# A change to a kernel

A Trainium2 kernel in raw Bass. Each change is traced through the code before it is run; then its result is given, and at the end why.

## The inputs

From the reference program:

~~~python
kernel_name = 'mk_hybrid_d1_jaxref_r8_f1d7cb'
~~~

The reference program's inputs, by name, type and shape:

~~~text
L0_attn_a_hidden_states: float32 [1, 2048, 256]
L0_attn_a_Wq: float32 [256, 384]
L0_attn_a_Wk: float32 [256, 384]
L0_attn_a_Wv: float32 [256, 384]
L0_attn_a_Wa: float32 [256, 6]
L0_attn_a_Wb: float32 [256, 6]
L0_attn_a_Wg: float32 [256, 384]
L0_attn_a_Wo: float32 [384, 256]
L0_attn_a_conv_q: float32 [384, 4]
L0_attn_a_conv_k: float32 [384, 4]
L0_attn_a_conv_v: float32 [384, 4]
L0_attn_a_rms_w: float32 [64]
L0_attn_b_Wq: float32 [256, 256]
L0_attn_b_Wkv: float32 [256, 64]
L0_attn_b_Wk: float32 [64, 256]
L0_attn_b_Wv: float32 [64, 256]
L0_attn_b_Wo: float32 [256, 256]
L0_ffn_gate_up_proj: float32 [8, 352, 256]
L0_ffn_down_proj: float32 [8, 256, 176]
L0_ffn_router_w: float32 [8, 256]
~~~

## The kernel

This version passes the check below. Parts that the changes do not touch are left out, as marked.

~~~python
from contextlib import ExitStack
import numpy as np
import concourse.bass as bass
from concourse import mybir
P = 128
F32 = mybir.dt.float32
F32R = mybir.dt.float32r
BF16 = mybir.dt.bfloat16
I32 = mybir.dt.int32
U32 = mybir.dt.uint32
ALU = mybir.AluOpType
ACT = mybir.ActivationFunctionType
AX = mybir.AxisListType
T, D = 2048, 256
KD = D // P
CH = 512
NCH = T // CH
TPC = CH // P
PAD = 4
EPS = 1e-5
HA, HV, TAPS = 6, 64, 4
# ... lines 22 to 25 left out
SLOT_TILES = 23
HB, HD = 16, 16
LAT = 64
PERSIST = 16
WIN = PERSIST + 2 * P
HG = HB // 2
STK = 3 * HD
# ... lines 33 to 37 left out
def before(it, k=1, n=1):
    return it * n + k
def build(nc, t, out):
    ctx = ExitStack()
    with ctx:
        def sb(name, shape, dt=F32):
            return ctx.enter_context(nc.sbuf_tensor(name, shape, dt))
        def sem(name):
            return ctx.enter_context(nc.semaphore(name))
# ... lines 47 to 51 left out
        xTh = sb("xTh", [P, KD, PAD + T], F32R)
        xTl = sb("xTl", [P, KD, PAD + T], F32R)
        xn = sb("xn", [P, T // P, D])
        stats = sb("stats", [P, TPC, 6])
        meanvar = sb("meanvar", [P, TPC, 2])
        rstd = sb("rstd", [P, TPC])
        vareps = sb("vareps", [P, TPC])
        minus_half = sb("minus_half", [P, 32])
        ident = sb("ident_sb", [P, P])
        bank = [ctx.enter_context(nc.psum_tensor(f"bank{i}", [P, 2, CH], F32)) for i in range(4)]
# ... lines 62 to 67 left out
        class Tail:
            def __init__(self, ph, base=0):
                self.turn0 = 0
                self.base = base
                self.y_ready = early_sem(f"y_ready{ph}")
                self.x_new = early_sem(f"x_new{ph}")
                self.stat_ready = early_sem(f"stat{ph}")
                self.mv_ready = early_sem(f"mv{ph}")
                self.vareps_ready = early_sem(f"vareps{ph}")
                self.rstd_ready = early_sem(f"rstd{ph}")
                self.xn_ready = early_sem(f"xn{ph}")
                self.xT_ready = early_sem(f"xT{ph}")
                self.xh_ready = early_sem(f"xh{ph}")
                self.xl_ready = early_sem(f"xl{ph}")
# ... lines 82 to 112 left out
        def tail_pe(pe, tl, it):
            pe.wait_ge(tl.xn_ready, now(it + tl.turn0, TPC, TPC))
            for k in range(KD):
                for i in range(TPC):
                    last = pe.transpose(psY[:, k, i * P:(i + 1) * P], xn[:, it * TPC + i, k * P:(k + 1) * P], ident[:])
# ... lines 118 to 178 left out
        recurrence(nc, ctx, rec_ctx, rec_wts, x, xn, xTh, xTl, yT, psY, bank, tl, credit, tail_stats_dve, tail_xn_dve, tail_split_dve,
                   tail_pool, tail_pe, tail_act, early_sem, ident, minus_half, m)
        nc.clear_and_free_semaphores(early_sems)
        nc.all_engine_barrier()
        ffn_sems = {}
# ... lines 184 to 191 stand in the diff
def recurrence_weights(nc, ctx, prep, t, sem):
    def sb(name, shape, dt=F32):
        return ctx.enter_context(nc.sbuf_tensor(name, shape, dt))
    wfh, wfl = sb("wfh", [P, KD, TAPS, 2 * P], F32R), sb("wfl", [P, KD, TAPS, 2 * P], F32R)
    wvh, wvl = sb("wvh", [P, KD, VT * P], F32R), sb("wvl", [P, KD, VT * P], F32R)
    wgh, wgl = sb("wgh", [P, KD, GT * P], F32R), sb("wgl", [P, KD, GT * P], F32R)
    woh, wol = sb("woh", [P, GT, D], F32R), sb("wol", [P, GT, D], F32R)
# ... lines 199 to 205 left out
    def pb(name, shape, dt=F32):
        return prep.enter_context(nc.sbuf_tensor(name, shape, dt))
# ... lines 208 to 229 left out
    def load(sp):
        for dst, src in loads:
            sp.dma_start(dst, src).then_inc(a_in, 16)
# ... lines 233 to 245 left out
        for h, l, raw in ((wvh, wvl, wv_raw), (wabh, wabl, wab_raw)):
# ... lines 247 to 265 left out
        for h, l, raw in ((wgh, wgl, wg_raw), (woh, wol, wo_raw)):
# ... lines 267 to 270 left out
def recurrence(nc, octx, ctx, wts, x, xn, xTh, xTl, yT, psY, bank, tl, credit, tail_stats_dve, tail_xn_dve, tail_split_dve,
               tail_pool, tail_pe, tail_act, osem, ident, minus_half, m):
    wfh, wfl, wvh, wvl, wgh, wgl, woh, wol, wabh, wabl, sel, selr, headsum, convv, rmsw, sscale = wts
    with ctx:
        def sb(name, shape, dt=F32):
            return ctx.enter_context(nc.sbuf_tensor(name, shape, dt))
        sem = osem
# ... lines 278 to 328 left out
        with nc.Block() as block:
            @block.tensor
            def _(pe):
                credit(pe, (vg_ready, NVG), (f_ready, 1), (ab_ready, 1), (beta_ready, 1), (alpha_ready, 1),
                       (ss_ready, 1), (rT_ready, 1), (rb_ready, 1), (tl.y_ready, 1), (tl.xT_ready, 1))
                def angles(it, u):
# ... lines 335 to 337 left out
                    for j in range(TAPS):
                        for k in range(KD):
                            cols = bass.ds(it * CH + PAD - TAPS + 1 + j, CH)
                            for wt, xx in ((wfh, xTh), (wfl, xTh), (wfh, xTl)):
                                last = pe.matmul(psV[:, u], wt[:, k, j, u * P:(u + 1) * P], xx[:, k, cols],
# ... lines 343 to 346 left out
                def project(it, dst, wh, wl, c0, c1):
                    n = 0
                    for k in range(KD):
                        cols = bass.ds(it * CH + PAD, CH)
                        for wt, xx in ((wh, xTh), (wl, xTh), (wh, xTl)):
                            last = pe.matmul(dst, wt[:, k, c0:c1], xx[:, k, cols],
# ... lines 353 to 369 left out
                def betas(it):
# ... lines 371 to 374 left out
                    for u in range(UNITS):
                        pe.matmul(psB[:, u], sel[:, 2 + u], sgh[:], start=True, stop=False)
                        last = pe.matmul(psB[:, u], sel[:, 2 + u], sgl[:], start=False, stop=True)
                    last.then_inc(beta_ready, 1)
                def alphas(it):
                    pe.wait_ge(o2_ready, before(it, GT, GT))
                    for u in range(UNITS):
                        pe.matmul(psF[:, u], sel[:, u], sgh[:], start=True, stop=False)
                        last = pe.matmul(psF[:, u], sel[:, u], sgl[:], start=False, stop=True)
                    last.then_inc(alpha_ready, 1)
                def squares(it):
                    for g in range(GT):
                        pe.wait_ge(sq_ready, now(it, g + 1, GT))
                        for i in range(TPC):
                            last = pe.matmul(psB[:, 0, i * HA:(i + 1) * HA], sq[:, g, i * P:(i + 1) * P],
# ... lines 390 to 392 left out
                def rms_transposed(it, ahead):
# ... lines 394 to 396 left out
                    for i in range(TPC):
                        last = pe.transpose(psB[0:HA, 1, i * P:(i + 1) * P], rms[:, i * HA:(i + 1) * HA], ident[:])
                    last.then_inc(rT_ready, 1)
                def rms_spread(it):
                    pe.wait_ge(rl_ready, now(it))
                    for u in range(UNITS):
                        pe.matmul(psF[:, u], selr[0:HA, u], rmsh[:], start=True, stop=False)
                        last = pe.matmul(psF[:, u], selr[0:HA, u], rmsl[:], start=False, stop=True)
# ... lines 405 to 506 left out
            def _(dve):
# ... lines 508 to 525 left out
                def taps(it, j):
                    for i in range(VT):
                        src = vraw[:, i, PAD - TAPS + 1 + j:PAD - TAPS + 1 + j + CH]
# ... lines 529 to 619 left out
class Routed:
    def __init__(self, nc, octx, t, sem):
        def sb(name, shape, dt=F32):
            return octx.enter_context(nc.sbuf_tensor("f_" + name, shape, dt))
# ... lines 624 to 651 left out
        self.small_in, self.w_in = sem("f_small_in"), sem("f_w_in")
# ... lines 653 to 656 left out
        self.y_out = [sem(f"f_y_out{i}") for i in range(YB)]
        self.got = [sem(f"f_got{i}") for i in range(GB)]
        self.mix_done, self.x_new = sem("f_mix"), sem("f_xnew")
        self.st_done, self.mv_done, self.ve_done, self.rstd_done = sem("f_st"), sem("f_mv"), sem("f_ve"), sem("f_rstd")
        self.xn_done, self.xT_done, self.xh_done, self.xl_done = sem("f_xn"), sem("f_xT"), sem("f_xh"), sem("f_xl")
    def load(self, sp, t):
        sp.dma_start(self.r_raw[:], t["wr"].rearrange("(k p) m -> p k m", p=P)).then_inc(self.small_in, 16)
        sp.dma_start(self.t_raw[:], t["tri"]).then_inc(self.small_in, 16)
        sp.dma_start(self.lower[:], t["lower"].broadcast_to([P, NE * NE])).then_inc(self.small_in, 16)
        sp.dma_start(self.tile_index[:], t["tile"]).then_inc(self.small_in, 16)
        for k in range(KD):
            sp.dma_start(self.gu[:, k], t["wgu"][k * P:(k + 1) * P]).then_inc(self.w_in, 16)
        sp.wait_ge(self.prep, 1)
        for h in range(2):
            sp.dma_start(self.xs[h].rearrange("(t p) d -> p t d", p=P),
                         self.zero[:].unsqueeze(1).broadcast_to([P, SLOT_TILES, D])).then_inc(self.filled, 16)
# ... lines 673 to 676 left out
    def prepare(self, dve):
        dve.wait_ge(self.small_in, 64)
        dve.tensor_copy(self.wr[:, :, 0], self.r_raw[:]).then_inc(self.prep, 1)
        dve.tensor_copy(self.tri[:], self.t_raw[:])
# ... lines 681 to 687 stand in the diff
NTH = T // P // 2
NU = 2 * NTH
NG = 2 * SLOT_TILES
TAKEN, RANKED, COPIED, EXPERTS_KNOWN, SLOTS_KNOWN, DIFF_KNOWN, SHARED = 2, 10, 12, 19, 29, 32, 35
def routed(turn, h, n):
    return (2 * turn + h) * SHARED + n
def tile_no(turn, j):
    return turn * NG + j
def unit_no(turn, c):
    return turn * NU + c
def uses(n, i, ring):
    return (n - 1 - i) // ring + 1 if n > i else 0
def pe_logits(pe, m, xTh, xTl, h, dst, skip=0):
    for i in range(NTH):
        cols = slice(skip + (h * NTH + i) * P, skip + (h * NTH + i + 1) * P)
        for k in range(KD):
            pe.matmul(dst[:, i * 2 * NE:(i + 1) * 2 * NE], xTh[:, k, cols], m.wr[:, k].rearrange("p a e -> p (a e)"),
                      start=k == 0, stop=True, skip_group_check=True)
            mm = pe.matmul(dst[:, i * 2 * NE:i * 2 * NE + NE], xTl[:, k, cols], m.wr[:, k, 0],
                           start=False, stop=True, skip_group_check=True)
    mm.then_inc(m.lg_ready, 1)
def pe_ranks(pe, m, turn, h, dst):
    pe.wait_ge(m.route, routed(turn, h, RANKED))
    chosen = m.both[:].rearrange("p e i -> p (e i)")
    pe.matmul(dst[:, 0:NE * NTH], m.tri[:], chosen, start=True, stop=True)
    pe.matmul(dst[:, NE * NTH:2 * NE * NTH], m.ones[:], chosen, start=True, stop=True).then_inc(m.pre_ready, 1)
class Routing:
    def __init__(self, dve, m, turn, h):
        self.dve, self.m, self.turn, self.h, self.n = dve, m, turn, h, 0
# ... lines 717 to 720 left out
    def take(self, src):
# ... lines 722 to 754 left out
    def experts(self):
        dve, m = self.dve, self.m
        self.step(dve.tensor_reduce(m.cnt[:], m.tot[:].rearrange("p (e i) -> p e i", e=NE), AX.X, ALU.add))
        self.step(dve.tensor_scalar(m.tiles_e[:], m.cnt[:], P / 2 - 0.5, 1.0 / P, ALU.add, ALU.mult))
        self.step(dve.tensor_scalar(m.tiles_e[:], m.tiles_e[:], MAGIC, -MAGIC, ALU.add, ALU.add))
        self.step(dve.tensor_tensor_scan(m.ends[:], m.ones8[:, 0:NE], m.tiles_e[:], 0.0, ALU.mult, ALU.add))
        self.step(dve.tensor_tensor(m.past[:], m.tile_index[:].unsqueeze(2).broadcast_to([1, SLOT_TILES, NE]),
                                    m.ends[0:1].unsqueeze(1).broadcast_to([1, SLOT_TILES, NE]), ALU.is_ge))
        self.step(dve.tensor_reduce(m.eidf[:], m.past[:], AX.X, ALU.add))
        self.step(dve.tensor_scalar(m.eid[:, self.h], m.eidf[:], NE - 1.0, 2.0 * FH, ALU.min, ALU.mult))
        assert self.n == EXPERTS_KNOWN
# ... lines 766 to 804 left out
def pool_gather(pool, m, back, turn, c):
    h, i, n = c // NTH, c % NTH, unit_no(turn, c)
    if i == 0:
        for r in range(YB):
            pool.wait_ge(m.y_out[r], 16 * uses(tile_no(turn, (h + 1) * SLOT_TILES), r, YB))
    if n >= GB:
        pool.wait_ge(m.x_new, n - GB + 1)
    for e in range(2):
        pool.indirect_dma_start(back[:, n % GB, e], None, m.ys[h],
                                bass.IndirectOffsetOnAxis(m.slots[:, h, e, i:i + 1], 0)).then_inc(m.got[n % GB], 16)
def pool_deviation(pool, m, vareps, meanvar, rstd, minus_half, c):
    pool.wait_ge(m.mv_done, c + 1)
    pool.tensor_scalar(vareps[:, 0:1], meanvar[:, 0, 1:2], EPS, None, ALU.add).then_inc(m.ve_done, 1)
    pool.wait_ge(m.ve_done, c + 1)
    pool.wait_ge(m.xn_done, c)
    pool.tensor_tensor(rstd[:, 0:1], vareps[:, 0:1], minus_half[:, 0:1], ALU.pow).then_inc(m.rstd_done, 1)
def dve_mix(dve, m, back, xblk, turn, c):
    n = unit_no(turn, c)
    dve.wait_ge(m.got[n % GB], 32 * (n // GB + 1))
    dve.scalar_tensor_tensor(xblk(c), back[:, n % GB, 0], m.share[:, 0, c:c + 1], xblk(c), ALU.mult, ALU.add)\
       .then_inc(m.mix_done, 1)
    dve.wait_ge(m.mix_done, n + 1)
    dve.scalar_tensor_tensor(xblk(c), back[:, n % GB, 1], m.share[:, 1, c:c + 1], xblk(c), ALU.mult, ALU.add)\
       .then_inc(m.x_new, 1)
def dve_unit_stats(dve, m, stats, meanvar, xblk, c):
    dve.wait_ge(m.x_new, c + 1)
    dve.bn_stats(stats[:, 0, :], xblk(c)).then_inc(m.st_done, 1)
    dve.wait_ge(m.st_done, c + 1)
    if c > 0:
        dve.wait_ge(m.rstd_done, c)
    dve.bn_aggr(meanvar[:, 0, :], stats[:, 0, :]).then_inc(m.mv_done, 1)
def dve_unit_norm(dve, m, xn, meanvar, rstd, xblk, c):
    dve.wait_ge(m.rstd_done, c + 1)
    dve.tensor_scalar(xn[:, c], xblk(c), meanvar[:, 0, 0:1], rstd[:, 0:1], ALU.subtract, ALU.mult).then_inc(m.xn_done, 1)
def pe_unit_transposed(pe, m, xn, ident, psZ, c, users=1):
    pe.wait_ge(m.xn_done, c + 1)
    if c >= users:
        pe.wait_ge(m.xl_done, c - users + 1)
    for k in range(KD):
        mm = pe.transpose(psZ[:, k * P:(k + 1) * P], xn[:, c, k * P:(k + 1) * P], ident[:])
    mm.then_inc(m.xT_done, 1)
def act_unit_high(act, m, xTh, psZ, c):
    act.wait_ge(m.xT_done, c + 1)
    act.activation(xTh[:, :, c * P:(c + 1) * P], psZ[:, 0:D].rearrange("p (k c) -> p k c", k=KD), ACT.Copy).then_inc(m.xh_done, 1)
def dve_unit_low(dve, m, xTh, xTl, psZ, c):
    dve.wait_ge(m.xh_done, c + 1)
    dve.tensor_tensor(xTl[:, :, c * P:(c + 1) * P], psZ[:, 0:D].rearrange("p (k c) -> p k c", k=KD),
                      xTh[:, :, c * P:(c + 1) * P].bitcast(F32), ALU.subtract).then_inc(m.xl_done, 1)
def experts(nc, m, back, x, xn, xTh, xTl, stats, meanvar, vareps, rstd, minus_half, bank, osem, sems, ident, last,
            at=None, out=None, stored=None):
# ... lines 855 to 859 left out
    ctx = ExitStack()
    def sem(name):
        if name not in sems:
            sems[name] = osem("f_" + name)
        return sems[name]
    with ctx:
        def sb(name, shape, dt=F32):
            return ctx.enter_context(nc.sbuf_tensor(f"f{turn + 1}_{name}", shape, dt))
# ... lines 868 to 875 left out
            at.raw_in(sb("raw", [P, 1152]))
# ... lines 877 to 886 left out
        def xblk(c):
# ... lines 888 to 895 left out
        with nc.Block() as block:
            @block.sync
            def _(sp):
                def load(j):
                    g = tiles(j)
                    sp.wait_ge(m.sent[j // NT], 256 * (turn + 1))
                    if g >= XB:
                        sp.wait_ge(tx_done, g - XB + 1)
                    sp.dma_start(xin[:, g % XB], m.xs[j // NT][j % NT * P:(j % NT + 1) * P]).then_inc(x_in[g % XB], 16)
# ... lines 905 to 1138 left out
def expert_inputs(a):
    gup = np.asarray(a["L0_ffn_gate_up_proj"])
    lower = (np.arange(NE)[None, :] < np.arange(NE)[:, None]).astype(np.float32).reshape(1, -1)
    return {
        "wgu": gup.transpose(2, 0, 1).reshape(D, NE * 2 * FH),
        "wd": np.concatenate([np.asarray(a["L0_ffn_down_proj"]).transpose(2, 0, 1),
                              np.zeros((FH, NE, 2 * FH - D), np.float32)], 2).reshape(FH, NE * 2 * FH),
        "wr": np.asarray(a["L0_ffn_router_w"]).T,
        "lower": lower,
# ... lines 1148 to 1154 stand in the diff
    SLOTS = HB // 2
    NQUAD = SLOTS // 2
    HV1 = HD + 1
    CG = 32
    SCALE = HD ** -0.5
    LEAD = 2
    ctx = ExitStack()
# ... lines 1162 to 1180 stand in the diff
        VP = sb("VP", [P, NQUAD, 4 * CG])
        OT = sb("OT", [P, NQUAD * P])
        prob = sb("prob", [P, 2, 2, 2 * 2 * P])
        pp = sb("pp", [P, 2 * P])
        m = sb("m", [P, 2, SLOTS])
        mp = sb("mp", [P, 2, SLOTS])
        nm = sb("nm", [P, 2, HB])
        nmT = sb("nmT", [HB, 2, P], F32R)
# ... lines 1189 to 1211 stand in the diff
        k_ready, kh_done, kl_done = sem("b_k"), sem("b_kh"), sem("b_kl")
        v_ready, v_done = sem("b_v"), sem("b_vdone")
        q_in, k_in = [sem("b_q_in0"), sem("b_q_in1")], [sem("b_k_in0"), sem("b_k_in1")]
# ... lines 1215 to 1219 left out
        pp_zero, vp_done, pv_done, ot_done, o_ready = sem("b_pp_zero"), sem("b_vp"), sem("b_pv"), sem("b_ot"), sem("b_o")
# ... lines 1221 to 1225 left out
        xn_done, xT_ready, xh_done, xl_done = sem("b_xn"), sem("b_xT"), sem("b_xh"), sem("b_xl")
        def quad(n, u):
            return NQUAD * n + u
        def halves(n):
            return 96 * (n // 2 + 1)
        def ring(n):
            return slice((n % RING) * P, (n % RING + 1) * P)
        def ring2(hc):
            return slice((2 * hc % RING) * P, (2 * hc % RING + 2) * P)
        def xblk(b):
            return x[:, b * D:(b + 1) * D]
        NSTEP = NQUAD + 1
        PERIODS = NB + 4
        PROJ = {}
        for hc in range(1, NHC):
            PROJ[2 * hc - 2, 0] = ("lat", hc)
# ... lines 1242 to 1255 stand in the diff
                        sp.wait_ge(q_pads, 2)
                    if hc >= 3:
                        sp.wait_ge(t_ready, quad(2 * hc - 5, NQUAD))
                    for half in range(2):
                        for blk, src in enumerate((qh, ql, qh)):
                            rows = slice(64 * half + HD * blk, 64 * half + HD * blk + HD)
                            sp.dma_start(QS[rows, :, ring2(hc)].bitcast(F32),
                                         src[64 * half:64 * half + 64].bitcast(F32)).then_inc(q_in[hc % 2], 16)
                def stack_k(hc):
                    sp.wait_ge(kl_done, hc + 1)
                    if hc == 0:
                        sp.wait_ge(k_pads, 2)
                    if hc >= 3:
                        sp.wait_ge(t_ready, quad(2 * hc - 4, NQUAD))
                    for half in range(2):
                        for blk, src in enumerate((kh, kh, kl)):
                            rows = slice(64 * half + HD * blk, 64 * half + HD * blk + HD)
                            sp.dma_start(KS[rows, :, ring2(hc)].bitcast(F32),
                                         src[64 * half:64 * half + 64].bitcast(F32)).then_inc(k_in[hc % 2], 16)
                def max_rows(n):
                    sp.wait_ge(nmt_done, n + 1)
                    for half in range(2):
                        row = 64 * half + 3 * HD
                        sp.dma_start(QS[row:row + 1, :, ring(n)].bitcast(F32),
                                     nmT[half * SLOTS:(half + 1) * SLOTS, n % 2].bitcast(F32)).then_inc(nm_in[n % 2], 16)
# ... lines 1281 to 1284 left out
                for i in range(HB // 2):
                    c = i % 4 * CG
                    sp.dma_start(VP[i * PERSIST:(i + 1) * PERSIST, i // 4:NQUAD:2, c:c + HV1],
                                 V[0:PERSIST, 0].rearrange("p (g i) d -> p g i d", g=2)[:, :, i]).then_inc(vp_in, 16)
                for n in range(PERIODS):
                    if 0 <= n - 1 < NB:
                        max_rows(n - 1)
                    hc = n // 2 + 1
                    if hc < NHC and n % 2 == 0:
                        stack_q(hc)
# ... lines 1295 to 1303 stand in the diff
                    r = 64 * half
                    pool.tensor_copy(KP[r:r + STK, :, half * PERSIST:(half + 1) * PERSIST],
                                     KS[r:r + STK, :, 0:PERSIST]).then_inc(kp_done, 1)
                    for i in range(NQUAD):
                        c = (2 * i + half) * PERSIST
                        pool.tensor_copy(KPT[r:r + STK + 1].rearrange("p (g i) c -> p g i c", g=2)[:, :, i, c:c + PERSIST],
                                         KS[r:r + STK + 1].rearrange("p (g i) c -> p g i c", g=2)[:, :, i, 0:PERSIST])\
# ... lines 1311 to 1316 stand in the diff
                    pool.tensor_tensor(rstd[:, 0:1], vareps[:, 0:1], minus_half[:, 0:1], ALU.pow).then_inc(rstd_done, 1)
                def keep(b, u):
                    pool.wait_ge(e_done, quad(b, u + 1))
                    halves_of = prob[:, quad(b, u) % 2].rearrange("p h (i w k) -> p (h i) w k", i=2, w=2)
# ... lines 1321 to 1325 left out
                for n in range(PERIODS):
                    b = n - LEAD
                    for u in range(NSTEP):
                        if 0 <= b < NB and u >= 1:
# ... lines 1330 to 1335 stand in the diff
                    n = 0
                    for k in range(KD):
                        for w, xx in ((wh, xTh), (wl, xTh), (wh, xTl)):
                            mm = pe.matmul(dst, w[name][:, k, c0:c1], xx[:, k, hc * 2 * P:(hc + 1) * 2 * P],
# ... lines 1340 to 1342 left out
                def task(what, hc):
                    if what == "lat":
                        if hc == 0:
                            pe.wait_ge(wl_done, 1)
                        else:
# ... lines 1348 to 1353 stand in the diff
                            pe.wait_ge(wl_done, 2)
                        pe.wait_ge(latl_done, hc + 1)
                        if hc >= 2:
                            pe.wait_ge(nmt_done, 2 * hc - 2)
                        for g in range(KD):
                            mm = project(psJ[:, g * 2 * P:(g + 1) * 2 * P], "bq", g * P, (g + 1) * P, hc)
                        mm.then_inc(q_ready, 1)
                    elif what == "k":
                        if hc == 0:
                            pe.wait_ge(wl_done, 3)
                        pe.wait_ge(ql_done, hc + 1)
                        if 2 * hc - 2 >= 4:
                            pe.wait_ge(xl_done, 2 * hc - 5)
                        for g in range(KD):
                            for n, (w, z) in enumerate(((wh, lath), (wl, lath), (wh, latl))):
                                mm = pe.matmul(psJ[:, g * 2 * P:(g + 1) * 2 * P], w["bk"][:, g * P:(g + 1) * P], z[:],
                                               start=n == 0, stop=n == 2)
                        mm.then_inc(k_ready, 1)
                    else:
                        if hc == 0:
                            pe.wait_ge(wl_done, 4)
# ... lines 1375 to 1382 left out
                def scores(n, u):
# ... lines 1384 to 1396 left out
                    for i in range(2):
                        for half in range(2):
                            rows = slice(64 * half, 64 * half + STK)
# ... lines 1400 to 1423 left out
                def transposed(b, u):
# ... lines 1425 to 1431 left out
                    for i in range(2):
                        for w in range(2):
                            if b == 0 and w == 0:
                                continue
                            for half in range(2):
                                rows = slice(64 * half, 64 * half + 64)
# ... lines 1438 to 1452 left out
                def values_persist(b):
                    if b == 0:
                        pe.wait_ge(pp_zero, 1)
                        pe.wait_ge(vp_in, 16 * HB // 2)
# ... lines 1457 to 1464 left out
                def values(b, u):
# ... lines 1466 to 1468 left out
                    for w in range(2):
                        if b == 0 and w == 0:
                            continue
                        for i in range(2):
                            for half in range(2):
                                j = 2 * i + half
                                c = (2 * i + w) * P
                                mm = pe.matmul(psO[CG * j:CG * j + HV1, u * P:(u + 1) * P], V[:, (b - 1 + w) % RING, 4 * u + j],
                                               prob[:, quad(b, u) % 2, half, c:c + P],
                                               start=False, stop=True, skip_group_check=True)
# ... lines 1479 to 1485 stand in the diff
                    mm.then_inc(o_ready, 1)
                def max_transposed(n):
                    pe.wait_ge(nm_done, n + 1)
                    if n % 2 == 1 and n // 2 + 2 <= NHC - 1:
                        pe.wait_ge(latl_done, n // 2 + 3)
                    elif n % 2 == 0 and n // 2 + 1 <= NHC - 1:
                        pe.wait_ge(kl_done, n // 2 + 2)
                    elif n >= 4:
                        pe.wait_ge(xl_done, n - 3)
                    pe.transpose(psJ[0:HB, 0:P], nm[:, n % 2], ident[:]).then_inc(mt_ready, 1)
# ... lines 1496 to 1502 left out
                def project_out(b):
                    pe.wait_ge(ol_done, b + 1)
                    if b == 0:
                        pe.wait_ge(wl_done, 5)
# ... lines 1507 to 1525 left out
                for n in range(PERIODS):
                    b = n - LEAD
                    for u in range(NSTEP):
# ... lines 1529 to 1542 left out
                        if u == 0 and 0 <= b - 1 < NB:
                            values(b - 1, NQUAD - 1)
# ... lines 1545 to 1550 left out
                        if (n, u) in PROJ:
                            task(*PROJ[n, u])
                        if u == 1 and 0 <= n - 1 < NB:
                            max_transposed(n - 1)
                        if u == 3 and 0 <= n - 3 < NB:
# ... lines 1556 to 1561 stand in the diff
                    if what == "lat":
                        act.wait_ge(lat_ready, hc + 1)
                        if hc > 0:
                            act.wait_ge(v_ready, hc)
                        act.activation(lath[:], psJ[0:LAT, 0:2 * P], ACT.Copy).then_inc(lath_done, 1)
                    elif what == "q":
                        act.wait_ge(q_ready, hc + 1)
                        if hc > 0:
                            act.wait_ge(q_in[(hc - 1) % 2], halves(hc - 1))
                        act.activation(qh[:].rearrange("p k c -> p (k c)"), psJ, ACT.Copy).then_inc(qh_done, 1)
                    elif what == "k":
                        act.wait_ge(k_ready, hc + 1)
                        if hc > 0:
                            act.wait_ge(k_in[(hc - 1) % 2], halves(hc - 1))
                        act.activation(kh[:].rearrange("p k c -> p (k c)"), psJ, ACT.Copy).then_inc(kh_done, 1)
                    else:
                        act.wait_ge(v_ready, hc + 1)
                        if hc == 0:
                            act.wait_ge(v_ones, 1)
                        if hc >= 3:
                            act.wait_ge(pv_done, quad(2 * hc - 4, NQUAD))
                        r = 2 * hc % RING
                        act.activation(V[:, r:r + 2, :, 0:HD],
                                       psJ.rearrange("p (j h d) -> p j h d", j=2, d=HD), ACT.Copy).then_inc(v_done, 1)
                def expo(b, u):
# ... lines 1587 to 1589 left out
                    dst = prob[:, quad(b, u) % 2]
# ... lines 1591 to 1600 left out
                def values_out(b):
                    act.wait_ge(pv_done, quad(b, NQUAD))
                    if b > 0:
                        act.wait_ge(o_ready, b)
                    act.activation(OT[:], psO, ACT.Copy).then_inc(ot_done, 1)
                def max_out(n):
# ... lines 1607 to 1609 left out
                    act.activation(nmT[:, n % 2], psJ[0:HB, 0:P], ACT.Copy).then_inc(nmt_done, 1)
                def out_high(b):
                    act.wait_ge(oT_ready, b + 1)
                    if b > 0:
                        act.wait_ge(y_ready, b)
                    act.activation(oTh[:].rearrange("p k c -> p (k c)"), psY[:, 0:D], ACT.Copy).then_inc(oh_done, 1)
                def tail_high(b):
# ... lines 1617 to 1625 stand in the diff
                for n in range(PERIODS):
                    b = n - LEAD
                    for u in range(NSTEP):
                        if 0 <= b < NB:
# ... lines 1630 to 1635 left out
                        if (n, u) in PROJ:
                            task(*PROJ[n, u])
                        if u == 1 and 0 <= n - 1 < NB:
                            max_out(n - 1)
                        if u == 3 and 0 <= n - 3 < NB:
# ... lines 1641 to 1646 stand in the diff
                    if what == "lat":
                        dve.wait_ge(lath_done, hc + 1)
                        dve.tensor_tensor(latl[:], psJ[0:LAT, 0:2 * P], lath[:].bitcast(F32), ALU.subtract).then_inc(latl_done, 1)
                    elif what == "q":
                        dve.wait_ge(qh_done, hc + 1)
                        dve.tensor_tensor(ql[:].rearrange("p k c -> p (k c)"), psJ,
                                          qh[:].rearrange("p k c -> p (k c)").bitcast(F32), ALU.subtract).then_inc(ql_done, 1)
                    elif what == "k":
                        dve.wait_ge(kh_done, hc + 1)
                        dve.tensor_tensor(kl[:].rearrange("p k c -> p (k c)"), psJ,
                                          kh[:].rearrange("p k c -> p (k c)").bitcast(F32), ALU.subtract).then_inc(kl_done, 1)
# ... lines 1658 to 1665 left out
                def maxima_persist(n):
                    if n >= 2:
                        dve.wait_ge(mt_ready, n - 1)
                    if n == 0:
                        dve.wait_ge(m_done, quad(0, NQUAD))
# ... lines 1671 to 1679 left out
                def normalize(b):
# ... lines 1681 to 1685 left out
                    dve.tensor_tensor(on[:].rearrange("p (h d) -> p h d", d=HD), o_heads[:, :, 0:HD],
                                      rinv[:].unsqueeze(2).broadcast_to([P, HB, HD]), ALU.mult).then_inc(on_done, 1)
                def out_low(b):
                    dve.wait_ge(oh_done, b + 1)
                    dve.tensor_tensor(oTl[:].rearrange("p k c -> p (k c)"), psY[:, 0:D],
                                      oTh[:].rearrange("p k c -> p (k c)").bitcast(F32), ALU.subtract).then_inc(ol_done, 1)
                def add_and_stats(b):
                    dve.wait_ge(y_ready, b + 1)
                    dve.tensor_tensor(xblk(b), psY[:, D:2 * D], xblk(b), ALU.add).then_inc(x_new, 1)
                    dve.wait_ge(x_new, b + 1)
                    dve.bn_stats(stats[:, 0, :], xblk(b)).then_inc(st_done, 1)
# ... lines 1697 to 1699 left out
                    dve.bn_aggr(meanvar[:, 0, :], stats[:, 0, :]).then_inc(mv_done, 1)
                def tail_norm(b):
# ... lines 1702 to 1704 left out
                    dve.tensor_scalar(xn[:, b, :], xblk(b), meanvar[:, 0, 0:1], rstd[:, 0:1], ALU.subtract, ALU.mult)\
                       .then_inc(xn_done, 1)
                def tail_low(b):
# ... lines 1708 to 1730 stand in the diff
                        if n < NB:
                            if u < NQUAD:
                                maxima(n, u)
                            else:
                                maxima_persist(n)
                        if (n, u) in PROJ:
                            task(*PROJ[n, u])
# ... lines 1738 to 1742 left out
                            if 0 <= n - 4 < NB:
                                tail_norm(n - 4)
                        if u == 3 and 0 <= n - 4 < NB:
# ... lines 1746 to 1751 stand in the diff
    mask = np.stack([np.where(r > c, 0.0, MASKED), np.where(r <= c, 0.0, MASKED)], 1)
    order = np.arange(D).reshape(D // 64, 4, HD).transpose(0, 2, 1).reshape(-1)
    heads = [g_ * 8 + half * 4 + j for j in range(4) for g_ in range(2) for half in range(2)]
    byslot = np.concatenate([np.arange(h * HD, (h + 1) * HD) for h in heads])
    return {"bq": g("Wq")[:, order], "bkv": g("Wkv"), "bk": g("Wk")[:, order], "bv": g("Wv")[:, byslot],
            "bo": g("Wo")[byslot],
            "bmask": mask.astype(np.float32), "blater": (c > r).astype(np.int32)}
def kernel(**inputs):
# ... lines 1760 to 1763 left out
    t = {n[3:]: nc.dram_tensor(n, v.shape, mybir.dt.from_np(v.dtype), kind="ExternalInput").ap()
         for n, v in arrays.items()}
    out = nc.dram_tensor("out_dram", (T, D), F32, kind="ExternalOutput").ap()
# ... lines 1767 to 1769 left out
~~~

## The check

Each version is built for the chip and then run in the instruction-level simulator with its race detector on. The run must end, and the outputs must be finite and agree with the reference within bounds. A version can fail by a data race, a semaphore race, a deadlock, NaN or inf, wrong values, a read of memory that it has not written, or a refusal by the build. The simulator fills memory that was never written with NaN and refuses most reads of bytes that still belong to an earlier tile.

## Change 1, to the kernel above

~~~diff
--- before.py
+++ after.py
@@ -184,8 +184,10 @@
         stored = sem("stored")
         back = sb("back", [P, GB, 2, D])
         common = (x, xn, xTh, xTl, stats, meanvar, vareps, rstd, minus_half, bank, sem)
-        experts(nc, m, back, *common, ffn_sems, ident, last=False)
-        attention(nc, t, m, *common, ident)
+        with ExitStack() as at_ctx:
+            at = AttentionConstants(nc, at_ctx, t, sem)
+            experts(nc, m, back, *common, ffn_sems, ident, last=False, at=at)
+            attention(nc, at, m, back, *common, ident)
         experts(nc, m, back, *common, ffn_sems, ident, last=True, out=out, stored=stored)
 def heads_of_tile(u):
     return [p // 32 if u == 0 else 4 + (p % 64) // 32 for p in range(P)]
@@ -681,7 +683,7 @@
         dve.wait_ge(self.prep, 4)
         dve.tensor_tensor(self.wr[:, :, 1], self.r_raw[:], self.wr[:, :, 0].bitcast(F32), ALU.subtract)
 HOIST = (False, False)
-SPREAD_COMBINE = False
+SPREAD_COMBINE = True
 RANKS_AT, SHARES_AT = 3, 8
 WEIGHT_STEPS = (9, 10, 11, 12, 15)
 YB, GB = 3, 3
@@ -1148,7 +1150,61 @@
         "tri": np.triu(np.ones((P, P), np.float32), 1),
         "tile": np.arange(SLOT_TILES, dtype=np.float32).reshape(1, -1),
     }
-def attention(nc, t, routing, x, xn, xTh, xTl, stats, meanvar, vareps, rstd, minus_half, bank, sem, ident):
+class AttentionConstants:
+    names = ("bkv", "bq", "bk", "bv", "bo")
+    def __init__(self, nc, ctx, t, osem):
+        def sb(name, shape, dt=F32):
+            return ctx.enter_context(nc.sbuf_tensor("b_" + name, shape, dt))
+        def sem(name):
+            return osem("b_" + name)
+        shapes = {"bkv": [P, KD, LAT], "bq": [P, KD, D], "bk": [LAT, D], "bv": [LAT, D], "bo": [P, KD, D]}
+        self.src = t
+        self.wh = {n: sb(n + "h", shapes[n], F32R) for n in self.names}
+        self.wl = {n: sb(n + "l", shapes[n], F32R) for n in self.names}
+        self.maskf = sb("maskf", [P, 2, P])
+        self.maskT = sb("maskT", [P, 2, P], BF16)
+        self.eye = sb("eye", [P, P], BF16)
+        self.eye8 = sb("eye8", [P, HB // 2, PERSIST], BF16)
+        self.later = sb("later", [P, P], I32)
+        self.QS, self.KS = sb("QS", [P, HB // 2, 6 * P], F32R), sb("KS", [P, HB // 2, 6 * P], F32R)
+        self.w_in = {n: sem("in_" + n) for n in self.names}
+        self.mask_in, self.wh_done, self.wl_done = sem("mask_in"), sem("wh"), sem("wl")
+        self.q_pads, self.k_pads, self.masks_done = sem("q_pads"), sem("k_pads"), sem("masks")
+    def raw_in(self, flat):
+        self.raw = {"bkv": flat[:, 0:128].rearrange("p (k c) -> p k c", k=KD),
+                    "bq": flat[:, 128:640].rearrange("p (k c) -> p k c", k=KD),
+                    "bk": flat[0:LAT, 640:896], "bv": flat[0:LAT, 896:1152],
+                    "bo": flat[:, 128:640].rearrange("p (k c) -> p k c", k=KD)}
+    def load(self, sp):
+        for n in self.names[:-1]:
+            src = self.src[n].rearrange("(k p) m -> p k m", p=P) if n in ("bq", "bkv") else self.src[n]
+            sp.dma_start(self.raw[n], src).then_inc(self.w_in[n], 16)
+        sp.dma_start(self.maskf[:], self.src["bmask"]).then_inc(self.mask_in, 16)
+        sp.dma_start(self.later[:], self.src["blater"]).then_inc(self.mask_in, 16)
+    def load_last(self, sp):
+        sp.wait_ge(self.wl_done, 2)
+        sp.dma_start(self.raw["bo"], self.src["bo"].rearrange("(k p) m -> p k m", p=P)).then_inc(self.w_in["bo"], 16)
+    def weight_high(self, act, i):
+        n = self.names[i]
+        act.wait_ge(self.w_in[n], 16)
+        act.activation(self.wh[n][:], self.raw[n], ACT.Copy).then_inc(self.wh_done, 1)
+    def weight_low(self, dve, i):
+        n = self.names[i]
+        dve.wait_ge(self.wh_done, i + 1)
+        dve.tensor_tensor(self.wl[n][:], self.raw[n], self.wh[n][:].bitcast(F32), ALU.subtract).then_inc(self.wl_done, 1)
+    def constants(self, dve, ident):
+        dve.wait_ge(self.mask_in, 32)
+        dve.tensor_copy(self.maskT[:], self.maskf[:]).then_inc(self.masks_done, 1)
+        dve.tensor_copy(self.eye[:], ident[:]).then_inc(self.masks_done, 1)
+        dve.tensor_copy(self.eye8[:], ident[:, 0:PERSIST].unsqueeze(1).broadcast_to([P, HB // 2, PERSIST])).then_inc(self.masks_done, 1)
+    def pads(self, pool):
+        for rows in (slice(32, 64), slice(96, 128)):
+            pool.memset(self.KS[rows].bitcast(F32), 1.0).then_inc(self.k_pads, 1)
+        for rows in (slice(32, 64), slice(96, 128)):
+            pool.memset(self.QS[rows].bitcast(F32), 0.0).then_inc(self.q_pads, 1)
+        pool.wait_ge(self.k_pads, 2)
+        pool.wait_ge(self.q_pads, 2)
+def attention(nc, at, routing, back, x, xn, xTh, xTl, stats, meanvar, vareps, rstd, minus_half, bank, sem, ident):
     NB = T // P
     NHC = NB // 2
     RING = 6
@@ -1162,19 +1218,11 @@
     with ctx:
         def sb(name, shape, dt=F32):
             return ctx.enter_context(nc.sbuf_tensor("b_" + name, shape, dt))
-        shapes = {"bkv": [P, KD, LAT], "bq": [P, KD, D], "bk": [LAT, D], "bv": [LAT, D], "bo": [P, KD, D]}
-        wh = {n: sb(n + "h", shapes[n], F32R) for n in shapes}
-        wl = {n: sb(n + "l", shapes[n], F32R) for n in shapes}
-        maskf = sb("maskf", [P, 2, P])
-        maskT = sb("maskT", [P, 2, P], BF16)
-        eye = sb("eye", [P, P], BF16)
-        eye8 = sb("eye8", [P, HB // 2, PERSIST], BF16)
-        later = sb("later", [P, P], I32)
+        wh, wl, maskT, eye, eye8, later, QS, KS = at.wh, at.wl, at.maskT, at.eye, at.eye8, at.later, at.QS, at.KS
+        wl_done, masks_done, q_pads, k_pads = at.wl_done, at.masks_done, at.q_pads, at.k_pads
         lath, latl = sb("lath", [LAT, 2 * P], F32R), sb("latl", [LAT, 2 * P], F32R)
         qh, ql = sb("qh", [P, KD, 2 * P], F32R), sb("ql", [P, KD, 2 * P], F32R)
         kh, kl = sb("kh", [P, KD, 2 * P], F32R), sb("kl", [P, KD, 2 * P], F32R)
-        QS = sb("QS", [P, SLOTS, RING * P], F32R)
-        KS = sb("KS", [P, SLOTS, RING * P], F32R)
         KP = sb("KP", [P, SLOTS, 2 * PERSIST], F32R)
         KPT = sb("KPT", [P, SLOTS, P], F32R)
         V = sb("V", [P, RING, HB, HV1])
@@ -1189,23 +1237,13 @@
         rinv = sb("rinv", [P, HB])
         on = sb("on", [P, D])
         oTh, oTl = sb("oTh", [P, KD, P], F32R), sb("oTl", [P, KD, P], F32R)
-        flat = prob[:].rearrange("p a b c -> p (a b c)")
-        raw = {"bkv": flat[:, 0:128].rearrange("p (k c) -> p k c", k=KD),
-               "bq": flat[:, 128:640].rearrange("p (k c) -> p k c", k=KD),
-               "bk": flat[0:LAT, 640:896], "bv": flat[0:LAT, 896:1152],
-               "bo": flat[:, 1152:1664].rearrange("p (k c) -> p k c", k=KD)}
         psS, psT = bank[0], bank[1]
         psO, psJ = bank[2][:, 0], bank[2][:, 1]
         psY, psX = bank[3][:, 0], bank[3][:, 1]
         own_s = psS[:].rearrange("p h (i w k) -> p h i w k", i=2, w=2)
         own_t = psT[:].rearrange("p h (i w k) -> p h i w k", i=2, w=2)
         o_heads = psX.rearrange("p (h s) -> p h s", s=CG)
-        w_in = {n: sem("b_in_" + n) for n in shapes}
-        mask_in = sem("b_mask_in")
-        wh_done, wl_done = sem("b_wh"), sem("b_wl")
-        q_pads, k_pads = sem("b_q_pads"), sem("b_k_pads")
         v_ones, kp_zero, vp_zero = sem("b_v_ones"), sem("b_kp_zero"), sem("b_vp_zero")
-        masks_done = sem("b_masks")
         kp_done, vp_in = sem("b_kp"), sem("b_vp_in")
         lat_ready, lath_done, latl_done = sem("b_lat"), sem("b_lath"), sem("b_latl")
         q_ready, qh_done, ql_done = sem("b_q"), sem("b_qh"), sem("b_ql")
@@ -1242,14 +1280,15 @@
             PROJ[2 * hc - 2, 2] = ("q", hc)
             PROJ[2 * hc - 2, 4] = ("k", hc)
             PROJ[2 * hc - 1, 2] = ("v", hc)
+        def step_of(s):
+            return s // NSTEP, s % NSTEP
+        UNIT = {step_of(2 + i): NTH + i for i in range(NTH)}
+        UNIT_NORM = {step_of(3 + i): NTH + i for i in range(NTH)}
+        UNIT_TURNED = {step_of(4 + i): NTH + i for i in range(NTH)}
+        UNIT_LOW = {step_of(5 + i): NTH + i for i in range(NTH)}
         with nc.Block() as block:
             @block.sync
             def _(sp):
-                for n in shapes:
-                    sp.dma_start(raw[n], t[n].rearrange("(k p) m -> p k m", p=P) if n in ("bq", "bkv", "bo") else t[n])\
-                      .then_inc(w_in[n], 16)
-                sp.dma_start(maskf[:], t["bmask"]).then_inc(mask_in, 16)
-                sp.dma_start(later[:], t["blater"]).then_inc(mask_in, 16)
                 def stack_q(hc):
                     sp.wait_ge(ql_done, hc + 1)
                     if hc == 0:
@@ -1295,9 +1334,11 @@
                         stack_k(hc)
             @block.gpsimd
             def _(pool):
-                pool.memset(QS[32:64].bitcast(F32), 0.0).then_inc(q_pads, 1)
-                pool.memset(KS[32:64].bitcast(F32), 1.0).then_inc(k_pads, 1)
-                pool.memset(KS[96:128].bitcast(F32), 1.0).then_inc(k_pads, 1)
+                pool.memset(V[:], 1.0).then_inc(v_ones, 1)
+                for c in range(NTH, NTH + GB - 1):
+                    pool_gather(pool, routing, back, 0, c)
+                pool.memset(KP[:].bitcast(F32), 0.0).then_inc(kp_zero, 1)
+                pool.memset(KPT[:].bitcast(F32), 0.0).then_inc(kp_zero, 1)
                 pool.wait_ge(k_in[0], 96)
                 pool.wait_ge(kp_zero, 2)
                 for half in range(2):
@@ -1311,6 +1352,8 @@
                             .then_inc(kp_done, 1)
                 def rstd_of(b):
                     pool.wait_ge(mv_done, b + 1)
+                    if b == 0:
+                        pool.wait_ge(routing.xn_done, NU)
                     pool.tensor_scalar(vareps[:, 0:1], meanvar[:, 0, 1:2], EPS, None, ALU.add).then_inc(ve_done, 1)
                     pool.wait_ge(ve_done, b + 1)
                     pool.wait_ge(xn_done, b)
@@ -1330,6 +1373,11 @@
                             keep(b, u - 1)
                         if u == 1 and 0 <= n - 4 < NB:
                             rstd_of(n - 4)
+                        if (n, u) in UNIT:
+                            c = UNIT[n, u]
+                            if c + GB - 1 < NU:
+                                pool_gather(pool, routing, back, 0, c + GB - 1)
+                            pool_deviation(pool, routing, vareps, meanvar, rstd, minus_half, c)
             @block.tensor
             def _(pe):
                 def project(dst, name, c0, c1, hc):
@@ -1348,6 +1396,8 @@
                             pe.wait_ge(v_done, hc)
                         if 2 * hc - 2 >= 5:
                             pe.wait_ge(xl_done, 2 * hc - 6)
+                        if hc == NHC // 2:
+                            pe.wait_ge(routing.xl_done, NU)
                         project(psJ[0:LAT, 0:2 * P], "bkv", 0, LAT, hc).then_inc(lat_ready, 1)
                     elif what == "q":
                         if hc == 0:
@@ -1479,7 +1529,9 @@
                     mm.then_inc(pv_done, 1)
                 def values_back(b):
                     pe.wait_ge(ot_done, b + 1)
-                    if b > 0:
+                    if b == 0:
+                        pe.wait_ge(routing.xl_done, NU)
+                    else:
                         pe.wait_ge(on_done, b)
                     for u in range(NQUAD):
                         mm = pe.transpose(psX[:, u * P:(u + 1) * P], OT[:, u * P:(u + 1) * P], ident[:])
@@ -1556,6 +1608,9 @@
                             out_transposed(n - 3)
                         if u == 3 and 0 <= n - 4 < NB:
                             tail_transposed(n - 4)
+                        if (n, u) in UNIT_TURNED:
+                            c = UNIT_TURNED[n, u]
+                            pe_unit_transposed(pe, routing, xn, ident, bank[3][:, c % 2], c, users=2)
             @block.scalar
             def _(act):
                 def task(what, hc):
@@ -1617,9 +1672,6 @@
                     act.wait_ge(xT_ready, b + 1)
                     act.activation(xTh[:, :, b * P:(b + 1) * P], psJ[:, 0:D].rearrange("p (k c) -> p k c", k=KD), ACT.Copy)\
                        .then_inc(xh_done, 1)
-                for i, n in enumerate(shapes):
-                    act.wait_ge(w_in[n], 16)
-                    act.activation(wh[n][:], raw[n], ACT.Copy).then_inc(wh_done, 1)
                 for what in ("lat", "q", "k", "v"):
                     task(what, 0)
                 act.wait_ge(wl_done, 5)
@@ -1641,6 +1693,9 @@
                             out_high(n - 3)
                         if u == 3 and 0 <= n - 4 < NB:
                             tail_high(n - 4)
+                        if (n, u) in UNIT_TURNED:
+                            c = UNIT_TURNED[n, u]
+                            act_unit_high(act, routing, xTh, bank[3][:, c % 2], c)
             @block.vector
             def _(dve):
                 def task(what, hc):
@@ -1708,23 +1763,10 @@
                     dve.wait_ge(xh_done, b + 1)
                     dve.tensor_tensor(xTl[:, :, b * P:(b + 1) * P], psJ[:, 0:D].rearrange("p (k c) -> p k c", k=KD),
                                       xTh[:, :, b * P:(b + 1) * P].bitcast(F32), ALU.subtract).then_inc(xl_done, 1)
-                dve.memset(QS[96:128].bitcast(F32), 0.0).then_inc(q_pads, 1)
-                for i, n in enumerate(shapes):
-                    dve.wait_ge(wh_done, i + 1)
-                    dve.tensor_tensor(wl[n][:], raw[n], wh[n][:].bitcast(F32), ALU.subtract).then_inc(wl_done, 1)
-                    if n == "bq":
-                        task("lat", 0)
-                task("q", 0)
-                task("k", 0)
-                dve.memset(V[:], 1.0).then_inc(v_ones, 1)
-                dve.memset(KP[:].bitcast(F32), 0.0).then_inc(kp_zero, 1)
-                dve.memset(KPT[:].bitcast(F32), 0.0).then_inc(kp_zero, 1)
+                for what in ("lat", "q", "k"):
+                    task(what, 0)
                 dve.memset(VP[:], 0.0).then_inc(vp_zero, 1)
                 dve.memset(pp[:], 0.0).then_inc(pp_zero, 1)
-                dve.wait_ge(mask_in, 32)
-                dve.tensor_copy(maskT[:], maskf[:]).then_inc(masks_done, 1)
-                dve.tensor_copy(eye[:], ident[:]).then_inc(masks_done, 1)
-                dve.tensor_copy(eye8[:], ident[:, 0:PERSIST].unsqueeze(1).broadcast_to([P, HB // 2, PERSIST])).then_inc(masks_done, 1)
                 for n in range(PERIODS):
                     b = n - LEAD
                     for u in range(NSTEP):
@@ -1746,6 +1788,14 @@
                             tail_low(n - 4)
                         if u == 4 and 0 <= n - 3 < NB:
                             out_low(n - 3)
+                        if (n, u) in UNIT_LOW:
+                            c = UNIT_LOW[n, u]
+                            dve_unit_low(dve, routing, xTh, xTl, bank[3][:, c % 2], c)
+                        if (n, u) in UNIT_NORM:
+                            dve_unit_norm(dve, routing, xn, meanvar, rstd, xblk, UNIT_NORM[n, u])
+                        if (n, u) in UNIT:
+                            dve_mix(dve, routing, back, xblk, 0, UNIT[n, u])
+                            dve_unit_stats(dve, routing, stats, meanvar, xblk, UNIT[n, u])
 def attention_inputs(a):
     g = lambda n: np.asarray(a["L0_attn_b_" + n])
     r, c = np.arange(P)[:, None], np.arange(P)[None, :]
~~~

### Trace

1. The hunks in order.
 - Build: `AttentionConstants` is allocated around the first `experts` and `attention`, `back` is passed on, and `t` is dropped.
 - `SPREAD_COMBINE` becomes True.
 - The new class holds wh, wl, maskf, maskT, eye, eye8, later, QS, KS and the semaphores w_in, mask_in, wh, wl, q_pads, k_pads, masks.
 - Attention aliases most of these. UNIT, UNIT_NORM, UNIT_TURNED and UNIT_LOW are added.
 - SP loads are removed. Pool gets the V, KP and KPT memsets, the gathers, and the deviations of units 8 to 15.
 - PE gets `routing.xl_done` waits and transposes into `bank[3]`. ACT and DVE get their unit parts, and their weight and mask work is removed.

2. Arguments. `attention(nc, at, m, back, *common, ident)` meets `(nc, at, routing, back, x, ..., sem, ident)`, eleven entries of `common` included. The local `m = sb("m", ...)` does not shadow `routing`. Both old and new semaphores come from the outer `sem` under the same "b_" names, once each, so no name is doubled.

3. Does the staging buffer hold the weights? `raw` has 1152 columns: bkv 0 to 128, bq 128 to 640, bk 640 to 896, bv 896 to 1152. The fifth, bo, reuses 128 to 640. `load_last` waits `wl_done` 2, which the DVE posts after bq's low part, itself after `wh_done` 2. Both readers of bq's bytes are finished, and this closes it. The calls of these methods inside `experts` stand in left-out lines; the printed `at.raw_in(sb("raw", [P, 1152]))` shows that the function already takes an `at`.

4. Pads. KS and QS rows 32:64 and 96:128 are memset, two increments each, to 1.0 and 0.0. Stacking waits `q_pads` 2 and `k_pads` 2 before its DMAs overwrite rows 32 to 47 and 96 to 111. Rows 49 to 63 keep QS zero against KS one, the same values as the removed memsets. Shapes are 8 slots by 768 columns, which equals SLOTS by RING * P.

5. Space. The constants add 13312 for weights, 2560 for masks and eyes, and 49152 for QS and KS: 65024 bytes per partition, plus 4608 for `raw`, during the first `experts`. The attention's own peak does not grow. The sizes of `experts` and `Routed` are largely left out, so that total cannot be formed. The large printed residents are xTh and xTl 32832, xn 16384 and back 6144.

6. Removed waits. The DVE posted v_ones, kp_zero twice and one q_pads. V, KP and KPT are now zeroed or filled on Pool, with v_ones 1 and kp_zero 2. ACT's `task("v", 0)` waits v_ones 1 before writing V, and Pool waits kp_zero 2 before copying. `later` and `maskf` are loaded under mask_in, waited at 32 in `constants`. Weight counts 1 to 5 keep the order bkv, bq, bk, bv, bo that PE waits for.

7. Step tables. NTH = 8 and NSTEP = 5. UNIT holds c = 8 at (0,2), 9 at (0,3), 10 at (0,4), 11 at (1,0), up to 15 at (1,4). NORM runs (0,3) to (2,0), TURNED (0,4) to (2,1), LOW (1,0) to (2,2). All lie inside PERIODS = 20.

8. Gathers. Before the loop Pool issues c = 8 and 9 (range(8, 10)); unit c then issues c + 2, so 10 to 15 go out at c = 8 to 13. Gather 8 waits `x_new` 6, gather 10 waits 8, gather 11 waits 9, which the DVE posts at unit 8. Slot n % 3 was last read by unit n - 3, and `x_new` n - 2 covers it. The DVE waits `got[8 % 3]` at 32 * 3 = 96: units 2, 5 and 8 give 96. Unit 15 uses slot 0 with 32 * 6 = 192: units 0, 3, 6, 9, 12 and 15. All 16 engines' increments of both DMAs are required, as the Trainium skill's DMA page demands of a completion semaphore.

9. Do the small tiles meet a hazard? `bn_aggr` for c = 8 waits `rstd_done` 8, so Pool's read of the previous variance is finished. The DVE runs norm c - 1 before mix c in one step, and its `bn_aggr` for c waits `st_done` c + 1, posted by a DVE instruction issued after that norm, so the mean is consumed first. Pool writes rstd after `xn_done` c. At the changeover, `rstd_of(0)` waits `routing.xn_done` 16 before it touches vareps or rstd, and the last norm is after `rstd_done` 16, so Pool's meanvar read is finished before attention's first `bn_aggr` on the DVE. Each read-after-write on the DVE has its wait: mix_done, x_new, st_done and, for the norm's read of meanvar, rstd_done.

10. PSUM. Unit 8 goes to bank[3][:, 0], unit 9 to bank[3][:, 1]. With users=2, PE waits `xl_done` 7 for c = 8, 8 for c = 9, 9 for c = 10. Count 9 means unit 8's low part has read its bank, after ACT's high part by `xh_done` 9. So the transpose of 10 into unit 8's bank collides with no reader. ACT's read and the DVE's read of one unit are ordered by xh_done. c = 15 waits 14, so unit 13 is finished.

11. Does attention use these banks too soon? `values_back(0)` writes psX after `routing.xl_done` 16. psY is written by out_transposed, which needs on, computed from psX, so it follows as well. Whether persist scores use another view of bank 3 stands in left-out lines; the printed maxima use psJ for their transpose.

12. Deadlock, first trip. Pool reaches (0,2) after `k_in[0]` 96, which rests on SP, DVE k and PE's initial tasks, none of which needs a unit. DVE (0,2) mixes 8 and posts mv_done 9; Pool posts rstd_done 9; DVE (0,3) norms; PE (0,4) transposes after task k; ACT (0,4) copies; DVE (1,0) subtracts. PE (1,1) waits `xl_done` 9, posted at DVE (1,0), whose maxima need only PE (1,0) scores. Max transpose 0 at (1,1) needs kl_done 2 from DVE (0,4). Every wait traced here points to an earlier step or to earlier work of the same step.

13. Last trip. Norm 15 at (2,0), PE 15 at (2,1) waits xl_done 14 from DVE (2,0), LOW 15 at (2,2). `values_back(0)` follows `values(0, 3)`, which runs at (3,0), so the count 16 arrives before PE must stop on it. No cycle appears.

14. Projection data. hc 0 to 3 read columns 0 to 1023, the units of the first half, finished before the attention block. hc = 4 is projected at (6,0) and waits `routing.xl_done` 16. The columns c * P used by `act_unit_high` match `hc * 2 * P`. Tail writes of block b come at period b + 4, behind the projection of that block. x for units 8 to 15 is complete at (1,4), far before `add_and_stats(8)`.

15. Turn 1 counts. mix_done and x_new still total 16 after turn 0, so n = 16 onward meets the same thresholds. ys and slots are no longer read once `got` is waited for. xn[:, 8:] is rewritten only in the later block, past the experts' own.

16. Weighing. No printed line gives a race, cycle or missing write. The riskiest new access is the unit transposes in bank 3 beside attention's psX and psY; `pe.wait_ge(routing.xl_done, NU)` in `values_back` closes it. What remains is the unseen part of `experts` under the flag and its space. The forecast is that the version passes.

Verdict before the run: it passes the check (chance of passing: 84 in 100).

### Result

The version failed with a data race.

~~~text
RaceCondition: Single-core race (core 0)
WRITE(b_pp) without proper synchronization with prior op READ(f1_yout) that updates f_y_out0 to 256, but this WRITE only waited on f_y_out0 >= 240. The prior op is SDMA packets on HWDGE queue of SP (qSPDynamicHW) engines 0,1,2,3,4,5,6,7,8,9,10,11,12,13,14,15 (#128 on engine 0).
Prior Instruction I-1987 :  SP DMACopy wait:S[f_y]>=46 out=[dt.float32@ys1_set+720896:[[256, 128], [1, 256]]] in=[dt.float32@f1_yout_set:[[768, 128], [1, 256]]] queue=qSPDynamicHW mode=Copy oob_is_err=True cce_op=AluOpType.bypass single_packet=False ant_dge_precooked=True  update:S[f_y_out0]+=16
Current Instruction I-8806 : DVE Memset out=[dt.float32@b_pp_set:[[256, 128], [1, 256]]] mode=Const constant=0  update:S[b_pp_zero]++1
~~~

## Trying a fix

The DVE's `pp` memset overwrites bytes of `f1_yout` while an SP store of the first `experts` may still read them. That store raises `f_y_out0` to 256; only 240 was covered before the memset. NG = 46, so `uses(46, r, YB)` gives 16, 15, 15 stores: the last, tile 45 (`f_y` 46), brings slot 0 to 256. The only printed wait for these totals is in `pool_gather` at c = 8. Moving that gather into attention put its wait beside the DVE's memset, and even behind Pool's own `V` memset. A block boundary does not finish an SP DMA nobody waited for. Every engine that writes newly allocated SBUF needs 256, 240, 240 first: SP, Pool, ACT and the DVE. Waiting there covers `V`, `lath` and `VP` too, whatever the layout, and keeps the spread gathers. PE writes only PSUM.

~~~diff
--- before.py
+++ after.py
@@ -1281,4 +1281,7 @@
             PROJ[2 * hc - 2, 4] = ("k", hc)
             PROJ[2 * hc - 1, 2] = ("v", hc)
+        def stores_landed(engine):
+            for r in range(YB):
+                engine.wait_ge(routing.y_out[r], 16 * uses(tile_no(0, NG), r, YB))
         def step_of(s):
             return s // NSTEP, s % NSTEP
@@ -1290,4 +1293,5 @@
             @block.sync
             def _(sp):
+                stores_landed(sp)
                 def stack_q(hc):
                     sp.wait_ge(ql_done, hc + 1)
@@ -1335,4 +1339,5 @@
             @block.gpsimd
             def _(pool):
+                stores_landed(pool)
                 pool.memset(V[:], 1.0).then_inc(v_ones, 1)
                 for c in range(NTH, NTH + GB - 1):
@@ -1673,4 +1678,5 @@
                     act.activation(xTh[:, :, b * P:(b + 1) * P], psJ[:, 0:D].rearrange("p (k c) -> p k c", k=KD), ACT.Copy)\
                        .then_inc(xh_done, 1)
+                stores_landed(act)
                 for what in ("lat", "q", "k", "v"):
                     task(what, 0)
@@ -1764,4 +1770,5 @@
                     dve.tensor_tensor(xTl[:, :, b * P:(b + 1) * P], psJ[:, 0:D].rearrange("p (k c) -> p k c", k=KD),
                                       xTh[:, :, b * P:(b + 1) * P].bitcast(F32), ALU.subtract).then_inc(xl_done, 1)
+                stores_landed(dve)
                 for what in ("lat", "q", "k"):
                     task(what, 0)
~~~

Each SBUF writer now starts attention only after all 46 stores have read `f1_yout`. The counts are exact for turn 0, all stores were issued in the earlier block, and their increments need nothing from attention, so no cycle arises. Turn 1 increments come after attention. No space is added. The remaining risk is a second fault behind this one, such as a left-out use of bank 3 beside the unit transposes; it looks smaller than the chance of passing. Chance of passing: 82 in 100.

The patched version failed with a data race.

~~~text
RaceCondition: Serialization hazard (Pool instruction with Q7 core 4 reading SBUF partitions 64-79 then Pool instruction with Q7 core 0 reading SBUF partitions 64-79): the earlier instruction completes at semaphore $132 >= 96 and engine Pool has only waited for $132 >= 64 when the current instruction issues; two Q7 cores both reading, or both writing, the same 16 SBUF partitions at the same time can corrupt data and hang the Pool engine (seen on trn2 hardware). Make the Pool engine wait for the earlier instruction's completion before it issues the current one.
Earlier instruction:
[cut]
~~~

### A second try, on top of the first

The first race is gone and one it hid shows; the first patch missed Pool's core mapping. The message is cut, but 96 against 64 fits `got[2]`: units 2, 5 and 8 raise it to 96, and gather 8 waits only `x_new` 6, behind unit 5's 64. Gather 8 reads `m.slots` from partition 0, so core 4 serves 64-79; the half = 1 copies read `KS` from partition 64, so core 0 does. The change put the gathers before those copies with no completion wait. Pool must first wait `got[2]` 96 and, for gather 9, `got[0]` 128. `v_ones` 1 covers the full `V` memset likewise. The reverse slip follows: gather 10 and deviation 8 start at partition 0 behind the copies without their completion. Each half posts 1 + NQUAD increments, so `kp_done` 10 closes that.

~~~diff
--- before.py
+++ after.py
@@ -1346,5 +1346,8 @@
                 pool.memset(KPT[:].bitcast(F32), 0.0).then_inc(kp_zero, 1)
                 pool.wait_ge(k_in[0], 96)
+                pool.wait_ge(v_ones, 1)
                 pool.wait_ge(kp_zero, 2)
+                for c in range(NTH, NTH + GB - 1):
+                    pool.wait_ge(routing.got[c % GB], 32 * (c // GB + 1))
                 for half in range(2):
                     r = 64 * half
@@ -1356,4 +1359,5 @@
                                          KS[r:r + STK + 1].rearrange("p (g i) c -> p g i c", g=2)[:, :, i, 0:PERSIST])\
                             .then_inc(kp_done, 1)
+                pool.wait_ge(kp_done, 2 * (1 + NQUAD))
                 def rstd_of(b):
                     pool.wait_ge(mv_done, b + 1)
~~~

Both directions are closed: the gathers and memsets complete before the copies that start at partition 64, and all ten copies complete before Pool's loop. The gathers need units 5 and 6, mixed in `experts`, and the `y_out` counts of its stores, and the copies are Pool's own, so no cycle arises. Later increments of `got` are issued behind these waits. No space is added. Left-out lines of `keep` or another use of bank 3 could still hide a fault. Chance of passing: 80 in 100.

The patched version passed the check.

The passing run confirms that both groups of waits together suffice; the patched version was not run on a chip. It cures both faults and adds more order than needed. "Every engine that writes newly allocated SBUF needs 256, 240, 240 first" is too broad: no run tested the SP or ACT wait alone, and `stack_q` and `stack_k` write `QS` and `KS`, allocated before `experts`. "waits only `x_new` 6" is false: gather 8 also runs `pool.wait_ge(m.y_out[r], ...)`. The `v_ones` wait adds nothing behind `kp_zero` 2 on the same in-order cores. That order may also put the gathers' own core work before the copies, since both counted memsets are issued behind the gathers. The check asks for the gathers' own counts, so whether a chip would meet the reported pair at this place is not shown. The `kp_done` wait closes the reverse order, which no message reported. Overlap between the last stores and attention's start is given up; the spread gathers stay.

## Why change 1 failed

A wait for an outgoing DMA protects a reused buffer only for engines ordered behind that wait. Before the change, gather 8 ran inside `experts`, and a DVE wait on its `got` carried the store's completion to the DVE before attention began. Afterwards the DVE first meets that gather in `dve_mix` at (0,2), past its memsets; `lat`, `q` and `k` wait on ACT counts, with no link to it. By the Trainium skill's DMA page only the full increment shows that a DMA is finished, so a chip could send zeros into `ys1`; how often is not run.

The second fault has its own rule. The Trainium skill's GPSIMD page says that completion gates what waits on an instruction's semaphore and does not hold back the next Pool instruction. Pool instructions whose operands start at different partitions can give one group of 16 partitions to different cores. Where both read, or both write, such a group, the later one must be ordered behind the earlier one's completion. Before the change no gather stood in front of the `KP` and `KPT` copies in attention, and no unit work directly behind them.

The trace in hindsight. Step 8 traced `x_new` and `got` for gather 8 but passed over the `pool.wait_ge(m.y_out[r], ...)` loop that runs exactly at i == 0, and so missed that this wait had moved from the experts' block to attention. It also asked only who reads `back`, not which Pool cores the gathers occupy.

Step 5 counted bytes and did not ask whose old bytes attention's own buffers take. Step 6 listed waits that went with removed blocks, but not those that the moved gathers and mixes had supplied. It checked `kp_zero` for the copies, yet not the start partitions of the Pool instructions on either side: `KS[r:r + STK, ...]` with r = 64 stands between gathers and deviations that start at partition 0. Listing each engine's waits before its first write of reused bytes, and Pool's start partitions in issue order, would have shown both faults. Step 16's "No printed line gives a race, cycle or missing write" is false for the race, and it put the chief risk in bank 3, which neither message mentions.

To carry over. When work that carried a wait on an outgoing DMA moves past the end of a buffer's context, check for every engine that first writes the reused bytes that its own waits reach that DMA's full count, here 256 on slot 0. When the moved work runs on Pool, also compare the start partitions of the instructions it now stands between, and see that the earlier one's completion is ordered before the later one where the starts differ and both read, or both write, one group of 16 partitions on different cores.
